# Split load of the edge-source indices, and a reworked tail of the second stage: output accumulators preloaded with residual plus bias, and the last block's third layer moved to another PSUM bank

A Trainium2 kernel in raw Bass, reviewed for correctness before it was run.

## The reference

~~~python
import numpy as np
import jax
import jax.numpy as jnp
def _softmax(x, axis=-1):
    return jax.nn.softmax(x, axis=axis)
def _gelu(x):
    return jax.nn.gelu(x, approximate=True)
def _silu(x):
    return jax.nn.silu(x)
def _sigmoid(x):
    return jax.nn.sigmoid(x)
def _layernorm(x, axis=-1, eps=1e-05):
    m = jnp.mean(x, axis=axis, keepdims=True)
    v = jnp.var(x, axis=axis, keepdims=True)
    return (x - m) / jnp.sqrt(v + eps)
def _scatter_add(tgt, idx, src, axis=0):
    return tgt.at[idx].add(src)
def _segment_sum(src, seg, n):
    return jax.ops.segment_sum(src, seg, n)
kernel_name = 'mk_gnn_resnorm_d2_gnn_r32_81ebd7'
def setup_inputs(seed: int=0):
    np.random.seed(seed)
    _w = jnp.asarray
    def _rec_inputs():
        import jax
        import jax.numpy as jnp
        _gk = jax.random.key(seed)
        x = -0.0002117 + 1 * jax.random.normal(jax.random.fold_in(_gk, 1), (3125, 256), jnp.float32)
        _s = jax.random.randint(jax.random.fold_in(_gk, 2), (25000,), 0, 3125, jnp.int32)
        _d = jax.random.randint(jax.random.fold_in(_gk, 3), (25000,), 0, 3125, jnp.int32)
        _loop = jnp.arange(3125, dtype=jnp.int32)
        src = jnp.concatenate([_s, _d, _loop])
        dst = jnp.concatenate([_d, _s, _loop])
        _o = jnp.argsort(dst, stable=True)
        src = src[_o]
        dst = dst[_o]
        edge_attr_64 = 0.000279952 + 1.00013 * jax.random.normal(jax.random.fold_in(_gk, 12), (53125, 64), jnp.float32)
        edge_weight = jax.random.uniform(jax.random.fold_in(_gk, 14), (53125,), jnp.float32, 0.0, 0.03125)
        return (x, src, dst, edge_attr_64, edge_weight)
    x, src, dst, edge_attr_64, edge_weight = _rec_inputs()
    def _L0_gnn_setup():
        import jax, jax.numpy as jnp
        import numpy as np
        N_NODES = 3125
        N_EDGES = 100000
        DIM = 256
        LEAKY_SLOPE = 0.2
        EPS = 1e-12
        key = jax.random.key(seed)
        ks = jax.random.split(key, 8)
        embeddings = jax.random.normal(ks[0], (N_NODES, DIM), dtype=jnp.float32)
        edge_src = jax.random.randint(ks[1], (N_EDGES,), 0, N_NODES, dtype=jnp.int32)
        edge_dst = jax.random.randint(ks[2], (N_EDGES,), 0, N_NODES, dtype=jnp.int32)
        edge_val = jax.random.uniform(ks[3], (N_EDGES,), dtype=jnp.float32) / 32.0
        scale = 1.0 / np.sqrt(DIM)
        W1 = jax.random.normal(ks[4], (DIM, DIM), dtype=jnp.float32) * scale
        b1 = jax.random.normal(ks[5], (DIM,), dtype=jnp.float32) * 0.01
        W2 = jax.random.normal(ks[6], (DIM, DIM), dtype=jnp.float32) * scale
        b2 = jax.random.normal(ks[7], (DIM,), dtype=jnp.float32) * 0.01
        return {'embeddings': embeddings, 'edge_src': edge_src, 'edge_dst': edge_dst, 'edge_val': edge_val, 'W1': W1, 'b1': b1, 'W2': W2, 'b2': b2}
    _L0_gnn_all = _L0_gnn_setup()
    _L0_gnn_in = {k: v for k, v in _L0_gnn_all.items() if k in ('W1', 'b1', 'W2', 'b2')}
    del _L0_gnn_all
    def _L1_gnn_setup():
        import jax, jax.numpy as jnp
        import numpy as np
        N = 3125
        E = 10000
        CIN = 256
        EDIM = 64
        EEMB = 256
        H = 1024
        LN_EPS = 1e-05
        def _ln(x, g, b):
            m = jnp.mean(x, axis=-1, keepdims=True)
            v = jnp.var(x, axis=-1, keepdims=True)
            return (x - m) * jax.lax.rsqrt(v + LN_EPS) * g + b
        key = jax.random.key(seed)
        ks = jax.random.split(key, 16)
        def w(k, i, o):
            return (jax.random.normal(k, (i, o), jnp.float32) / np.sqrt(i)).astype(jnp.float32)
        return {'x': jax.random.normal(ks[0], (N, CIN), jnp.float32), 'edge_index': jax.random.randint(ks[1], (2, E), 0, N, dtype=jnp.int64), 'edge_attr': jax.random.normal(ks[2], (E, EDIM), jnp.float32), 'eps': jnp.float32(0.0), 'ee_w1': w(ks[3], EDIM, EEMB), 'ee_b1': jnp.zeros((EEMB,), jnp.float32), 'ee_w2': w(ks[4], EEMB, CIN), 'ee_b2': jnp.zeros((CIN,), jnp.float32), 'w1': w(ks[5], CIN, H), 'b1': jnp.zeros((H,), jnp.float32), 'g1': jnp.ones((H,), jnp.float32), 'be1': jnp.zeros((H,), jnp.float32), 'w2': w(ks[6], H, H), 'b2': jnp.zeros((H,), jnp.float32), 'g2': jnp.ones((H,), jnp.float32), 'be2': jnp.zeros((H,), jnp.float32), 'w3': w(ks[7], H, CIN), 'b3': jnp.zeros((CIN,), jnp.float32), 'bn_g': jnp.ones((CIN,), jnp.float32), 'bn_b': jnp.zeros((CIN,), jnp.float32)}
    _L1_gnn_all = _L1_gnn_setup()
    _L1_gnn_in = {k: v for k, v in _L1_gnn_all.items() if k in ('eps', 'ee_w1', 'ee_b1', 'ee_w2', 'ee_b2', 'w1', 'b1', 'g1', 'be1', 'w2', 'b2', 'g2', 'be2', 'w3', 'b3', 'bn_g', 'bn_b')}
    del _L1_gnn_all
    return {'x': x, 'src': src, 'dst': dst, 'edge_attr_64': edge_attr_64, 'edge_weight': edge_weight, 'L0_gnn_W1': _L0_gnn_in['W1'], 'L0_gnn_b1': _L0_gnn_in['b1'], 'L0_gnn_W2': _L0_gnn_in['W2'], 'L0_gnn_b2': _L0_gnn_in['b2'], 'L1_gnn_eps': _L1_gnn_in['eps'], 'L1_gnn_ee_w1': _L1_gnn_in['ee_w1'], 'L1_gnn_ee_b1': _L1_gnn_in['ee_b1'], 'L1_gnn_ee_w2': _L1_gnn_in['ee_w2'], 'L1_gnn_ee_b2': _L1_gnn_in['ee_b2'], 'L1_gnn_w1': _L1_gnn_in['w1'], 'L1_gnn_b1': _L1_gnn_in['b1'], 'L1_gnn_g1': _L1_gnn_in['g1'], 'L1_gnn_be1': _L1_gnn_in['be1'], 'L1_gnn_w2': _L1_gnn_in['w2'], 'L1_gnn_b2': _L1_gnn_in['b2'], 'L1_gnn_g2': _L1_gnn_in['g2'], 'L1_gnn_be2': _L1_gnn_in['be2'], 'L1_gnn_w3': _L1_gnn_in['w3'], 'L1_gnn_b3': _L1_gnn_in['b3'], 'L1_gnn_bn_g': _L1_gnn_in['bn_g'], 'L1_gnn_bn_b': _L1_gnn_in['bn_b']}
def reference(x, src, dst, edge_attr_64, edge_weight, L0_gnn_W1, L0_gnn_b1, L0_gnn_W2, L0_gnn_b2, L1_gnn_eps, L1_gnn_ee_w1, L1_gnn_ee_b1, L1_gnn_ee_w2, L1_gnn_ee_b2, L1_gnn_w1, L1_gnn_b1, L1_gnn_g1, L1_gnn_be1, L1_gnn_w2, L1_gnn_b2, L1_gnn_g2, L1_gnn_be2, L1_gnn_w3, L1_gnn_b3, L1_gnn_bn_g, L1_gnn_bn_b):
    import jax
    import jax.numpy as jnp
    def _L0_gnn_ref(embeddings, edge_src, edge_dst, edge_val, W1, b1, W2, b2):
        import jax, jax.numpy as jnp
        import numpy as np
        N_NODES = 3125
        N_EDGES = 100000
        DIM = 256
        LEAKY_SLOPE = 0.2
        EPS = 1e-12
        ego_emb = embeddings @ W1.T + b1
        messages = edge_val[:, None] * embeddings[edge_src]
        neighbor_emb = jax.ops.segment_sum(messages, edge_dst, num_segments=embeddings.shape[0])
        interaction_emb = neighbor_emb * embeddings
        side_emb = (neighbor_emb + interaction_emb) @ W2.T + b2
        out = ego_emb + side_emb
        out = jnp.where(out >= 0, out, LEAKY_SLOPE * out)
        norm = jnp.sqrt(jnp.sum(out * out, axis=1, keepdims=True))
        return out / jnp.maximum(norm, EPS)
    def _L1_gnn_ref(x, edge_index, edge_attr, eps, ee_w1, ee_b1, ee_w2, ee_b2, w1, b1, g1, be1, w2, b2, g2, be2, w3, b3, bn_g, bn_b):
        import jax, jax.numpy as jnp
        import numpy as np
        N = 3125
        E = 10000
        CIN = 256
        EDIM = 64
        EEMB = 256
        H = 1024
        LN_EPS = 1e-05
        def _ln(x, g, b):
            m = jnp.mean(x, axis=-1, keepdims=True)
            v = jnp.var(x, axis=-1, keepdims=True)
            return (x - m) * jax.lax.rsqrt(v + LN_EPS) * g + b
        n = x.shape[0]
        sl = jnp.arange(n, dtype=edge_index.dtype)
        ei = jnp.concatenate([edge_index, jnp.stack([sl, sl], axis=0)], axis=1)
        ea = jnp.concatenate([edge_attr, jnp.zeros((n, edge_attr.shape[1]), edge_attr.dtype)], axis=0)
        src, dst = (ei[0], ei[1])
        e = jax.nn.relu(ea @ ee_w1 + ee_b1) @ ee_w2 + ee_b2
        msg = x[src] + e
        agg = jax.ops.segment_sum(msg, dst, num_segments=n)
        h = (1.0 + eps) * x + agg
        h = jax.nn.relu(_ln(h @ w1 + b1, g1, be1))
        h = jax.nn.relu(_ln(h @ w2 + b2, g2, be2))
        y = h @ w3 + b3
        out = x + y
        out = _ln(out, bn_g, bn_b)
        return jax.nn.relu(out)
    edge_index = jnp.stack([src, dst])
    x = _layernorm(x + _L0_gnn_ref(x, src, dst, edge_weight, L0_gnn_W1, L0_gnn_b1, L0_gnn_W2, L0_gnn_b2), axis=-1)
    x = _layernorm(x + _L1_gnn_ref(x, edge_index, edge_attr_64, L1_gnn_eps, L1_gnn_ee_w1, L1_gnn_ee_b1, L1_gnn_ee_w2, L1_gnn_ee_b2, L1_gnn_w1, L1_gnn_b1, L1_gnn_g1, L1_gnn_be1, L1_gnn_w2, L1_gnn_b2, L1_gnn_g2, L1_gnn_be2, L1_gnn_w3, L1_gnn_b3, L1_gnn_bn_g, L1_gnn_bn_b), axis=-1)
    return x
_drawn_inputs = setup_inputs
def setup_inputs(seed=0):
    import zlib
    import numpy as np
    out = dict(_drawn_inputs(seed))
    spreads = {'L1_gnn_ee_b1': (0.0, 0.281),
     'L1_gnn_ee_b2': (0.0, 0.1),
     'L1_gnn_b1': (0.0, 2.0),
     'L1_gnn_g1': (1.0, 0.2),
     'L1_gnn_be1': (0.0, 0.332),
     'L1_gnn_b2': (0.0, 0.1),
     'L1_gnn_g2': (1.0, 0.2),
     'L1_gnn_be2': (0.0, 0.301),
     'L1_gnn_b3': (0.0, 0.1),
     'L1_gnn_bn_g': (1.0, 0.2),
     'L1_gnn_bn_b': (0.0, 0.1)}
    factors = {'edge_weight': 8.0,
     'L0_gnn_b1': 64.0,
     'L0_gnn_W2': 8.0,
     'L0_gnn_b2': 64.0,
     'L0_gnn_W1': 5.928}
    for name, (base, spread) in spreads.items():
        noise = np.random.default_rng([zlib.crc32(name.encode()), seed]).standard_normal(out[name].shape)
        drawn = base * np.exp(spread * noise) if base else spread * noise
        out[name] = jnp.asarray(drawn.astype(out[name].dtype))
    for name, factor in factors.items():
        out[name] = (out[name] * factor).astype(out[name].dtype)
    return out
~~~

## The kernel before

This version passed the check below.

Parts that the change does not touch are left out, as marked.

~~~python
from contextlib import ExitStack
import concourse.bass as bass
from concourse import mybir
F32 = mybir.dt.float32
F32R = mybir.dt.float32r
I32 = mybir.dt.int32
ALU = mybir.AluOpType
ACT = mybir.ActivationFunctionType
AX_X = mybir.AxisListType.X
N, E, D, ED, H = 3125, 53125, 256, 64, 1024
P = 128
BLOCKS = -(-N // P)
TILES = E // N
LAST_ROWS = N - (BLOCKS - 1) * P
LAST_TILES = -(-E // P) - (BLOCKS - 1) * TILES
ROWS_PADDED = BLOCKS * P
EDGES_PADDED = BLOCKS * TILES * P
EDGES = [1, 4]
PAIRS = [(0, 2), (2, 2), (4, 2), (6, 2), (8, 2), (10, 2), (12, 2), (14, 2), (16, 1)]
NP = len(PAIRS)
LAST_PAIRS = LAST_TILES // 2
FIRST_COUNT = 2
LAST_OH = 2
ABSENT_BLOCKS = 4
ABSENT = (BLOCKS - ABSENT_BLOCKS) * P
ZERO_ROW = ROWS_PADDED
assert LAST_TILES % 2 == 0
LEAD = 3
FIRST_HELD = 4
HELD_PAIRS = 3
EDGE_LEAD = 2
AHEAD = 4
ENDING = 3
CHUNKS = [(0, 6), (6, 6), (12, 5)]
KD = D // 128
KH = H // 128
ROWS, LOW = 33, 32
LN_EPS = 1e-5
NORM_EPS = 1e-12
SLOPE = 0.2
SUMS = 10
NEAR_TOLD = [1, 4, SUMS - 1]
SUMS_TOLD = [3, SUMS - 1]
# ... lines 44 to 47 left out
LANES, WINDOW = 1, 2
WINDOWS = 2
HALF = P // 2
# ... lines 51 to 129 left out
OH_SLOTS = TILES + 2 * EDGES[-1]
OH_GROUPS = [(0, 0), (1, 1), (2, 3), (4, 5), (6, 8), (9, 9)]
OH_FIRST = [3, 4, 1, 2, 5]
# ... lines 133 to 181 left out
def gnn_program(nc, x, xT, src, dst, weight, attrT, w1T, w2T, bias01, bias02, eps_in, ee_w1, ee_b1row, ee_b1,
                ee_w2, ee_b2, m_w1, m_b1, m_g1, m_be1, m_w2, m_b2, m_g2, m_be2, m_w3, m_b3, bn_g, bn_b,
                ident_in, out):
    x1_dram = nc.dram_tensor("x1_dram", (ROWS_PADDED, D), F32).ap()
    hbase_dram = nc.dram_tensor("hbase_dram", (ROWS_PADDED, D), F32).ap()
    table_dram = nc.dram_tensor("table_dram", (ROWS_PADDED + 1, 2 * D), F32).ap()
    with ExitStack() as keep:
        def sb(name, shape, dt, ctx=keep):
            return ctx.enter_context(nc.sbuf_tensor(name, shape, dt))
        def psum(name, shape, ctx):
            return ctx.enter_context(nc.psum_tensor(name, shape, F32))
        def sem(name, ctx=keep):
            return ctx.enter_context(nc.semaphore(name))
# ... lines 195 to 205 left out
        with ExitStack() as ca:
# ... lines 207 to 268 left out
            sa("spare1", [P, 232], F32)
            stores_base = nc.sbuf_base
            x1 = [sa(f"x1_{n}", [P, D], F32) for n in range(2)]
            table = [sa(f"table{n}", [P, 2, D], F32R) for n in range(2)]
            hb = [sa(f"hb{n}", [P, D], F32) for n in range(2)]
            ps_sum = [psum(f"ps_sum{n}", [P, 512], ca) for n in range(2)]
            ps_e = [psum(f"ps_e{n}", [P, 512], ca) for n in range(3)]
            ps_t = psum("ps_t", [128, 512], ca)
            ps_d = psum("ps_d", [P, 512], ca)
            ps_w = psum("ps_w", [P, 512], ca)
            consts = ma("consts")
            edges_in = ma("edges_in")
            src_in, weight_in, we1_in = ma("src_in"), ma("weight_in"), ma("we1_in")
            idx_ready = [ma(f"idx_ready{c}") for c in range(3)]
            attr_in = [ma(f"attr_in{c}") for c in range(3)]
            gathered = [ma(f"gathered{j}") for j in range(TILES)]
            issued = ma("issued")
            xs_in, xr_in, xT_in = ma("xs_in"), ma("xr_in"), ma("xT_in")
            late_xs_in, late_xT_in = ma("late_xs_in"), ma("late_xT_in")
            late_xr_in = [ma(f"late_xr_in{n}") for n in range(2)]
            pool_ready = ma("pool_ready")
            ones_row = ma("ones_row")
            prep = ma("prep")
            bad_ready, bad_total, level_ready = ma("bad_ready"), ma("bad_total"), ma("level_ready")
            rel_ready = ma("rel_ready")
# ... lines 294 to 317 left out
            DD = 11
            DA = 5
            X_READ, TABLE_MADE, HB_MADE = 4, 10, 11
            N_CONST = 16 * 12
            OPENED = range(1, BLOCKS - 2)
# ... lines 323 to 374 left out
        with ExitStack() as cb:
# ... lines 376 to 421 left out
            assert nc.sbuf_base <= stores_base
            ps_s = psum("ps_s", [P, 512], cb)
            ps_z = [psum(f"ps_z{n}", [P, 2, 512], cb) for n in range(2)]
            ps_tr = psum("ps_tr", [128, 2, 512], cb)
            ps_y = psum("ps_y", [P, 512], cb)
            consts2, norms_in = m2("consts2"), m2("norms_in")
            bias_in = [m2(f"bias_in{layer}") for layer in range(3)]
            w_high, w_copied, w_ready = m2("w_high"), m2("w_copied"), m2("w_ready")
            w3_lows = m2("w3_lows")
            prep2 = m2("prep2")
            z_open = [[m2(f"z_open{n}_{half}") for half in range(2)] for n in range(2)]
            y_open = m2("y_open")
            banks_written = m2("banks_written")
            rebased = m2("rebased")
            last_high = m2("last_high")
            split_high = [m2(f"split_high{n}") for n in range(2)]
            idx2_ready = [m2(f"idx2_ready{c}") for c in range(3)]
            got = [m2(f"got{j}") for j in range(TILES)]
            hb_in, x1_in, x1_last_in = m2("hb_in"), m2("x1_in"), m2("x1_last_in")
            oh2_ready = m2("oh2_ready")
            sum_done = m2("sum_done")
            h_half, h_ready = m2("h_half"), m2("h_ready")
            h_summed, window_open, carried = m2("h_summed"), m2("window_open"), m2("carried")
            window_lanes = m2("window_lanes")
            h_turned = m2("h_turned")
# ... lines 447 to 458 left out
            FIRST_Z, LATE_Z = 5, 6
            AHEAD_GROUPS = 3
            SPLIT_SUM = 3
            LATE = 1
            LATE_SUM = 6
            LAST_SUM = SUMS - 1
            FEW_AHEAD, MORE_AHEAD = 4, 13
            LN = 5
            FIN = 11
# ... lines 468 to 471 left out
            N_SPLIT = len(pieces)
            LAYER_1, LAYER_2 = 2 * KD, 2 * (KD + KH)
            FIRST_HALVES = LAYER_1 + KH
# ... lines 475 to 480 left out
            LAST = BLOCKS - 1
# ... lines 482 to 501 left out
                    return (a2, a1)[layer]
                return (a1, a2)[layer]
            def z_of(layer, p):
                return ps_z[0] if layer == 1 and isinstance(p, int) and p == LAST else ps_z[layer]
        block = keep.enter_context(nc.Block())
        @block.sync
        def _(sp):
            def load_attr(n, c):
                j, m = CHUNKS[c]
                sp.nop(nofuse=True)
                sp.dma_start(attr[0:ED, j * P:(j + m) * P],
                             attrT[:, bass.ds((n * TILES + j) * P, m * P)]).then_inc(attr_in[c], 16)
            sp.dma_start(src_all[:, :], src).then_inc(src_in, 16)
            sp.dma_start(dst_i[:, :, :].rearrange("p b j -> p (b j)"), dst).then_inc(edges_in, 16)
            sp.dma_start(w_sb[:, :], weight).then_inc(weight_in, 16)
            sp.dma_start(we1[0:ED, :], ee_w1).then_inc(we1_in, 16)
            sp.dma_start(we1[ED:ED + 1, :], ee_b1row).then_inc(we1_in, 16)
            load_attr(0, 0)
            sp.dma_start(ident[:, :], ident_in).then_inc(consts, 16)
            sp.dma_start(b0_raw[:, 0, :], bias01).then_inc(consts, 16)
            sp.dma_start(b0_raw[:, 1, :], bias02).then_inc(consts, 16)
            sp.dma_start(r0[:, :], ee_b1).then_inc(consts, 16)
            sp.dma_start(eb2[:, :], ee_b2).then_inc(consts, 16)
            sp.dma_start(eps_raw[:, :], eps_in).then_inc(consts, 16)
            for k in range(KD):
                sp.dma_start(w1T_sb[:, k, :], w1T[k * 128:(k + 1) * 128, :]).then_inc(consts, 16)
                sp.dma_start(w2T_sb[:, k, :], w2T[k * 128:(k + 1) * 128, :]).then_inc(consts, 16)
                sp.dma_start(we2[:, k, :], ee_w2[k * 128:(k + 1) * 128, :]).then_inc(consts, 16)
            def load_w1(k):
                sp.dma_start(w1_raw[:, one(k), :], piece(m_w1, k, 128)).then_inc(w_in, 16)
            def load_w2(k):
# ... lines 533 to 536 left out
            def load_weight_part(b, part):
# ... lines 538 to 541 left out
                if b == FIRST_COUNT + TILES + 2:
                    sp.wait_ge(s_turned, turns_at(TILES))
                    sp.dma_start(bias_0[:, cols], m_b1[:, cols]).then_inc(bias_in[0], 16)
                if b == FIRST_COUNT + TILES + 3:
                    tile, source = ((g1, m_g1), (be1, m_be1), (g2, m_g2), (be2, m_be2))[part]
# ... lines 547 to 598 left out
            def second_stage():
# ... lines 600 to 603 left out
                def load_x1(p, b):
                    wait(sp, fin, FIN * (p - 1) + X1_READ)
                    sp.nop(nofuse=True)
                    sp.dma_start(x1f[:, :], rows(x1_dram, b)).then_inc(x1_in, 16)
                def store(p, b):
                    sp.wait_ge(fin, FIN * (p + 1))
                    sp.nop(nofuse=True)
                    if is_last(b):
# ... lines 612 to 614 left out
                def load_bias(layer):
                    tile, source = ((bias_0, m_b1), (bias_12[:, 0:H], m_b2), (bias_12[:, H:H + D], m_b3))[layer]
                    sp.dma_start(tile[:, :], source).then_inc(bias_in[layer], 16)
                def load_norms():
                    for tile, source in ((bng, bn_g), (bnb, bn_b)):
# ... lines 620 to 633 left out
                def near():
# ... lines 635 to 640 left out
                    sp.nop(nofuse=True)
                    sp.dma_start(hbx[:, :], rows(x1_dram, block_at(LAST))).then_inc(x1_last_in, 16)
                    load_x1(LAST - 1, block_at(LAST - 1))
                    for p in range(LAST - 2, BLOCKS):
# ... lines 645 to 718 left out
                    store(b, 0)
                general_block(0)
                with sp.Fori(1, BLOCKS) as b:
                    general_block(b)
                second_general()
            sp.wait_ge(out_stored, 16 * BLOCKS)
        @block.gpsimd
        def _(pool):
            pool.iota(lane[:, :], [[1, ABSENT_BLOCKS * P]], base=-P, channel_multiplier=0,
                      allow_small_or_imprecise_dtypes=True).then_inc(pool_ready, 1)
            pool.iota(base[:, :], [[P, BLOCKS], [0, TILES]], base=0, channel_multiplier=0,
                      allow_small_or_imprecise_dtypes=True).then_inc(pool_ready, 1)
            pool.wait_ge(src_in, 16)
            def stage_idx(n, c):
                j0, m = CHUNKS[c]
                pool.tensor_copy(idx[c][:, :], src_all[:, tile_cols(n, j0, m)]).then_inc(idx_ready[c], 1)
            def gather_chunk(q, c):
                j0, m = CHUNKS[c]
                pool.wait_ge(idx_ready[c], q + 1)
                pool.nop(nofuse=True)
                for j in range(j0, j0 + m):
                    if j % 2 == 0:
                        pool.wait_ge(message, NP * q + j // 2 + 1)
                        pool.nop(nofuse=True)
                    pool.indirect_dma_start(
                        out=raw[:, j, :], out_offset=None, in_=x,
                        in_offset=bass.IndirectOffsetOnAxis(ap=idx[c][:, j - j0:j - j0 + 1], axis=0),
                    ).then_inc(gathered[j], 16)
            for j in range(TILES):
                pool.indirect_dma_start(
                    out=raw[:, j, :], out_offset=None, in_=x,
                    in_offset=bass.IndirectOffsetOnAxis(ap=src_all[:, j:j + 1], axis=0),
                    engine_sem=issued,
                ).then_inc(gathered[j], 16)
            pool.wait_ge(level_ready, 1)
            lvl = pool.value_load(level[0:1, 0:1])
            def near_gathers(q):
                for j in range(LAST_TILES if is_last(q) else TILES):
                    if j % 2 == 0 and q >= FIRST_HELD:
                        pool.wait_ge(edge_net, NP * q + j // 2 - EDGE_LEAD)
                    if j % 2 == 0:
                        pool.wait_ge(message, NP * (q - 1) + j // 2 + 1 + (HELD_PAIRS if q >= FIRST_HELD else 0))
                        pool.nop(nofuse=True)
                    pool.indirect_dma_start(
                        out=raw[:, j, :], out_offset=None, in_=x,
                        in_offset=bass.IndirectOffsetOnAxis(
                            ap=src_all[:, q * TILES + j:q * TILES + j + 1], axis=0),
# ... lines 766 to 785 left out
            def second_stage():
                def stage_idx(n, c):
                    j0, m = CHUNKS[c]
                    pool.tensor_copy(idx2[c][:, :], src_all[:, tile_cols(n, j0, m)]).then_inc(idx2_ready[c], 1)
                def gather_chunk(path, q, c):
                    j0, m = CHUNKS[c]
# ... lines 792 to 863 left out
        def _(pe):
# ... lines 865 to 869 left out
            lvl = pe.value_load(level[0:1, 0:1])
            pe.wait_ge(we1_in, 32)
            def edge_layer(q, k, start=0):
                j0, m = PAIRS[k]
# ... lines 874 to 878 left out
                mm.then_inc(edge_net, 1)
            def add_tile(bank, j, slot, start, stop):
                pe.matmul(ps_sum[bank][:, :], oh[:, slot, :], msg[:, j, 0, :], start=start, stop=False,
                          skip_group_check=True)
                return pe.matmul(ps_sum[bank][:, :], oh[:, slot, :], msg[:, j, 1, :], start=False, stop=stop,
                                 skip_group_check=True)
            def near_step(path, b, c, bank):
                _, j0, m = path.steps[c]
                first, last = near_sum_steps(b)[0], near_sum_steps(b)[-1]
# ... lines 888 to 1040 left out
            def second_stage():
# ... lines 1042 to 1114 left out
                def turn_h(path, b):
# ... lines 1116 to 1119 left out
                    mm.then_inc(h_turned, 1)
                def three(acc, left, right, stop):
                    for a, b in ((0, 0), (0, 1), (1, 0)):
                        mm = pe.matmul(acc, left[a], right[b], start=False, stop=stop and a == 1,
# ... lines 1124 to 1152 left out
                                pe.wait_ge(a_ready[0], 2 * b + k // 4 + 1)
                            for a in range(2):
                                pe.matmul(ps_z[1][:, n, :], a1[:, a, k, :], w[:, k, cols], start=False, stop=False,
                                          skip_group_check=True)
                    else:
                        for k in range(first, end):
                            mm = pe.matmul(ps_z[1][:, n, :], a1[:, 0, k, :], w[:, k, cols], start=False,
                                           stop=k == KH - 1, skip_group_check=True)
                        if end == KH:
                            mm.then_inc(z_done[1], 1)
                def layer3(b, half):
                    if half == 0:
                        pe.wait_ge(y_open, b + 1)
                    pe.wait_ge(a_ready[1], 2 * b + half + 1)
                    for k in range(half * KH // 2, (half + 1) * KH // 2):
                        mm = three(ps_y[:, 0:D], [a_of(1, b)[:, a, k, :] for a in range(2)],
                                   [w[:, k, :] for w in (w3_high, w3_low)], k == KH - 1)
                    if half == 1:
                        mm.then_inc(y_done, 1)
                def turn_z(path, layer, b, half, free=None):
                    if free:
                        pe.wait_ge(relu_out[free[0]], 2 * free[1] + half + 1)
                    elif layer == 0:
                        pe.wait_ge(hT_ready, b + 1)
                        wait(pe, relu_out[1], 2 * (b - 1) + half + 1)
# ... lines 1178 to 1272 left out
                def last_blocks(path):
# ... lines 1274 to 1279 left out
                    for half in range(2):
                        turn_z(path, 0, LAST, half, (1, LAST - 2))
                    layer2(LAST - 1, 1, FIRST_Z, KH)
                    layer2(LAST, 0, 0, LATE_Z)
                    for half in range(2):
                        turn_z(path, 1, LAST - 1, half, (0, LAST))
                    layer2(LAST, 0, LATE_Z, KH)
                    layer2(LAST, 1)
                    layer3(LAST - 1, 0)
                    layer3(LAST - 1, 1)
                    for half in range(2):
                        turn_z(path, 1, LAST, half, (1, LAST - 1))
                    pe.wait_ge(y_open, BLOCKS)
                    for quarter in range(4):
                        pe.wait_ge(a_ready[1], 2 * LAST + quarter + 1)
                        for k in range(2 * quarter, 2 * quarter + 2):
                            mm = three(ps_y[:, 0:D], [a2[:, a, k, :] for a in range(2)],
                                       [w[:, k, :] for w in (w3_high, w3_low)], k == KH - 1)
                    mm.then_inc(y_done, 1)
                def near_program(path):
                    first_block(path)
                    for i in range(1, LATE + 1):
                        late_iteration(path, i)
                    with pe.Fori(LATE + 1, BLOCKS - 2) as i:
                        iteration(path, i)
                    iteration(path, LAST - 1)
                    last_blocks(path)
                def general_program():
                    enter((dd, DD * BLOCKS))
# ... lines 1309 to 1349 left out
        def _(act):
            act.wait_ge(prep, 2)
            act.activation(warm[:, :], ln_eps[:, :], ACT.Sqrt)
            act.wait_ge(weight_in, 16)
            act.wait_ge(level_ready, 1)
            lvl = act.value_load(level[0:1, 0:1])
# ... lines 1356 to 1392 left out
            def open_edge(b):
                after(act, dd_of, b - 1, HB_MADE)
                act.activation(ps_w[:, 0:D], eb2[:, :], ACT.Copy).then_inc(w_open, 1)
            def read_counts(chain, first, bank):
                cols = slice(first * P, (first + 2) * P)
                act.activation(counts[chain][:, cols], bank[:, D:2 * D], ACT.Copy).then_inc(counts_copied, 1)
                if chain == 1:
                    act.wait_ge(counts_copied, 2 - first // 2)
# ... lines 1401 to 1516 left out
            def second_stage():
                def enter():
                    for layer in range(3):
                        act.wait_ge(bias_in[layer], 16)
                    act.wait_ge(banks_written, 1)
                    act.wait_ge(consts2, 64)
                def open_z(layer, b, n):
                    wait(act, zn_ready[layer][n], b)
                    source = (bias_0, bias_12)[layer]
                    act.activation(ps_z[layer][:, n, :], source[:, n * 512:(n + 1) * 512], ACT.Copy)\
                       .then_inc(z_open[layer][n], 1)
                def open_y(b):
                    wait(act, fin, FIN * (b - 1) + 1)
                    act.activation(ps_y[:, 0:D], bias_12[:, H:H + D], ACT.Copy).then_inc(y_open, 1)
                def open_window(p):
                    wait(act, carried, p - WINDOWS)
                    act.activation(ps_y[:, D:2 * D], lane[:, 0:D], ACT.Copy, scale=0.0).then_inc(window_open, 1)
                def h_high(b):
                    act.wait_ge(h_turned, b + 1)
# ... lines 1536 to 1566 left out
                def finish_std(b, n):
                    act.wait_ge(fin, FIN * b + (3, 9)[n])
                    act.activation(fm[:, 2 + n:3 + n], fm[:, 1:2] if n == 0 else fm[:, 5:6], ACT.Sqrt,
                                   bias=ln_eps[:, :]).then_inc(fstd, 1)
# ... lines 1571 to 1603 left out
                def late_iteration(i):
                    if i == 1:
                        act.wait_ge(bias_in[2], 16)
                    h_high(i)
                    if i + 1 == WINDOWS:
# ... lines 1609 to 1628 left out
                def last_relu():
                    def high_quarter(quarter):
                        ks = slice(2 * quarter, 2 * quarter + 2)
                        act.wait_ge(relu_out[1], 2 * LAST + quarter + 1)
                        act.activation(a2[:, 0, ks, :], aF[1][:, ks, :], ACT.Copy).then_inc(last_high, 1)
                    act.wait_ge(z_done[1], 2 * BLOCKS)
                    for k in range(KH):
# ... lines 1636 to 1639 left out
                        if k % 2 == 1:
                            ins.then_inc(relu_out[1], 1)
                        if k == 5:
                            finish_std(LAST - 1, 0)
                            high_quarter(2)
                    high_quarter(3)
                def open_last(n):
                    act.wait_ge(zn_ready[0][n], BLOCKS)
                    act.activation(z_of(1, LAST)[:, n, :], bias_12[:, n * 512:(n + 1) * 512], ACT.Copy)\
                       .then_inc(z_open[1][n], 1)
                def last_blocks():
                    h_high(LAST)
                    open_y(LAST - 1)
                    finish_std(LAST - 2, 0)
                    finish_std(LAST - 2, 1)
                    deviation(0, LAST)
                    normalize(0, LAST, (1, LAST - 2))
                    open_last(0)
                    relu(0, LAST, 0)
                    relu(0, LAST, 1)
                    open_last(1)
                    deviation(1, LAST - 1)
                    normalize(1, LAST - 1, (0, LAST))
                    relu(1, LAST - 1, 0)
                    relu(1, LAST - 1, 1)
                    deviation(1, LAST)
                    normalize(1, LAST, (1, LAST - 1))
                    open_y(LAST)
                    last_relu()
                    finish_std(LAST - 1, 1)
                    finish_std(LAST, 0)
                    finish_std(LAST, 1)
                def first_block():
                    act.wait_ge(bias_in[0], 64)
                    act.wait_ge(w_ready, 1)
                    open_z(0, 0, 0)
                    act.wait_ge(w_ready, 2)
                    open_z(0, 0, 1)
                    h_high(0)
                    weight_highs(4, KD + KH - 2)
# ... lines 1680 to 1682 left out
                    act.wait_ge(w_ready, 7)
                    act.wait_ge(bias_in[1], 16)
                    open_z(1, 0, 0)
                    act.wait_ge(consts2, 64)
# ... lines 1687 to 1735 left out
        def _(dve):
# ... lines 1737 to 1765 left out
            dve.wait_ge(prep, n_prep + 1)
            dve.tensor_tensor(level[:, :], holds[:, 0:1], holds[:, 1:2], ALU.add).then_inc(level_ready, 1)
            dve.wait_ge(level_ready, 1)
            dve.wait_ge(weight_in, 16)
            lvl = dve.value_load(level[0:1, 0:1])
            def constants():
                dve.wait_ge(consts, N_CONST)
                dve.tensor_scalar(r0[:, :], r0[:, :], 0.0, None, ALU.max).then_inc(prep, 1)
                dve.memset(bias0[:, :].bitcast(F32), 0.0).then_inc(prep, 1)
                dve.memset(bias1[:, :].bitcast(F32), 0.0).then_inc(prep, 1)
                dve.memset(lane_ones[:, :], 1.0).then_inc(prep, 1)
                dve.tensor_tensor(b0_all[:, :], b0_raw[:, 0, :], b0_raw[:, 1, :], ALU.add).then_inc(prep, 1)
                dve.wait_ge(prep, n_prep + 6)
                dve.tensor_copy(ones0[:, :], lane_ones[:, :]).then_inc(prep, 1)
# ... lines 1780 to 1783 left out
                dve.tensor_tensor(bias0[LOW:ROWS, :], b0_all[LOW:ROWS, :], bias0[LOW:ROWS, :].bitcast(F32),
                                  ALU.subtract).then_inc(bias0_ready, 1)
                dve.tensor_tensor(bias1[LOW:ROWS, :], eb2[LOW:ROWS, :], bias1[LOW:ROWS, :].bitcast(F32),
                                  ALU.subtract).then_inc(bias0_ready, 1)
                dve.tensor_scalar(eps_t[:, :], eps_raw[:, :], 2.0, None, ALU.add).then_inc(prep, 1)
                dve.wait_ge(prep, n_prep + 12)
            def near_oh(path, b, c, half=None):
# ... lines 1791 to 2007 left out
            def second_stage():
# ... lines 2009 to 2016 left out
                def direct_lows(first, end):
                    for n in range(first, end):
                        whole, high_part, low_part = pieces[n]
                        dve.wait_ge(w_high, n + 1)
                        dve.tensor_tensor(low_part, whole, high_part.bitcast(F32), ALU.subtract).then_inc(w3_lows, 1)
                def weight_lows_from_copies(first, end):
                    for m in range(first, end):
                        piece_at, half = half_of(m)
                        whole, _, low_part = (flat(part, half) for part in pieces[piece_at])
                        dve.wait_ge(w_copied, m + 1)
                        dve.tensor_tensor(low_part, whole, half_bank(m), ALU.subtract).then_inc(w_ready, 1)
                rel2 = rel[:, :, :].rearrange("p b j -> p (b j)")
                dst2 = dst_f[:, :, :].rearrange("p b j -> p (b j)")
# ... lines 2030 to 2053 left out
                def take_h(b, steps, loaded, windows=True):
# ... lines 2055 to 2057 left out
                    if isinstance(loaded, int) and loaded == 0:
                        dve.wait_ge(absent_added, 1)
                        dve.wait_ge(dd_end[-1], DD)
                        dve.tensor_tensor(h[:, :], ps_s[:, 0:D], hb_at(LAST, 0)[:, :], ALU.add).then_inc(h_ready, 1)
                        return
                    if windows and behind_window(b):
                        dve.wait_ge(carried, b - WINDOWS)
                    dve.tensor_tensor(h[:, :], ps_s[:, 0:D], hbx[:, :], ALU.add).then_inc(h_half, 1)
                    dve.wait_ge(h_half, loaded)
                    if not (windows and has_window(b)):
                        dve.tensor_tensor(h[:, :], ps_s[:, D:2 * D], h[:, :], ALU.add).then_inc(h_ready, 1)
                        return
                    dve.tensor_tensor(h[:, :], ps_s[:, D:2 * D], h[:, :], ALU.add).then_inc(h_summed, 1)
                    dve.wait_ge(h_summed, b - WINDOWS + 1)
                    dve.wait_ge(y_done, b - 1)
                    dve.tensor_tensor(h[HALF:P, :], ps_y[HALF:P, D:2 * D], h[HALF:P, :], ALU.add)\
                       .then_inc(h_ready, 1)
# ... lines 2075 to 2082 left out
                def stats(layer, b, n):
                    dve.wait_ge(z_done[layer], 2 * b + n + 1)
                    dve.bn_stats(bs[layer][:, n, :], z_of(layer, b)[:, n, :]).then_inc(ln[layer], 1)
                def aggregate(out_, in_, s, value):
                    dve.wait_ge(s, value)
                    dve.nop(nofuse=True)
# ... lines 2089 to 2096 left out
                def normalize(layer, b, free=None):
# ... lines 2098 to 2104 left out
                    dve.tensor_scalar(zn[:, 512:H], z_of(layer, b)[:, 1, :], m[:, 0:1], m[:, 3:4], ALU.subtract,
                                      ALU.mult).then_inc(zn_ready[layer][1], 1)
                def split(layer, b, half):
                    a = a_of(layer, b)
                    if layer == 0 and half == 0 and isinstance(b, int) and b == 0:
                        dve.wait_ge(x1_stored, 16 * BLOCKS)
                    if a is not (a1, a2)[layer]:
                        if layer == 0:
                            dve.wait_ge(y_done, LAST - 1)
                        else:
                            dve.wait_ge(z_done[1], 2 * LAST)
                    elif layer == 0:
                        wait(dve, z_done[1], 2 * b)
                    else:
                        wait(dve, y_done, b)
                    ks = slice(4 * half, 4 * half + 4)
                    dve.wait_ge(relu_out[layer], 2 * b + half + 1)
# ... lines 2122 to 2125 left out
                def last_split(quarter):
                    ks = slice(2 * quarter, 2 * quarter + 2)
                    if quarter < 2:
                        dve.wait_ge(z_done[1], 2 * BLOCKS)
                        dve.wait_ge(relu_out[1], 2 * LAST + quarter + 1)
                        dve.tensor_copy(a2[:, 0, ks, :], aF[1][:, ks, :]).then_inc(split_high[1], 1)
                        dve.wait_ge(split_high[1], 2 * LAST + quarter + 1)
                    else:
                        dve.wait_ge(last_high, quarter - 1)
                    dve.tensor_tensor(a2[:, 1, ks, :], aF[1][:, ks, :], a2[:, 0, ks, :].bitcast(F32), ALU.subtract)\
                       .then_inc(a_ready[1], 1)
                def step(b, n, ins):
                    ins.then_inc(fin, 1)
                    dve.wait_ge(fin, FIN * b + n)
                def x1_of(b):
                    return hbx if isinstance(b, int) and b == LAST else x1f
                def finish1(b):
                    dve.wait_ge(y_done, b + 1)
                    if x1_of(b) is hbx:
                        dve.wait_ge(x1_last_in, 16)
                    else:
                        dve.wait_ge(x1_in, 16 * (b + 1))
                    step(b, 1, dve.tensor_tensor(t[:, :], ps_y[:, 0:D], x1_of(b)[:, :], ALU.add))
                    step(b, 2, dve.bn_stats(fs[:, :], t[:, :]))
                    aggregate(fm[:, 0:2], fs[:, :], fin, FIN * b + 2)
                    dve.wait_ge(fin, FIN * b + 3)
                    dve.scalar_tensor_tensor(t[:, :], t[:, :], fm[:, 0:1], bng[:, :], ALU.subtract, ALU.mult)\
                       .then_inc(fin, 1)
                def finish2(b, first=5, end=10):
                    if first == 5:
                        dve.wait_ge(fstd, 2 * b + 1)
                        step(b, 5, dve.reciprocal(fm[:, 6:7], fm[:, 2:3]))
                        step(b, 6, dve.scalar_tensor_tensor(v[:, :], t[:, :], fm[:, 6:7], bnb[:, :], ALU.mult,
                                                            ALU.add))
                    if end == 10:
                        step(b, 7, dve.scalar_tensor_tensor(v[:, :], v[:, :], 0.0, x1_of(b)[:, :], ALU.max, ALU.add))
                        step(b, 8, dve.bn_stats(fs[:, :], v[:, :]))
                        aggregate(fm[:, 4:6], fs[:, :], fin, FIN * b + 8)
                def finish3(b):
                    dve.wait_ge(fstd, 2 * b + 2)
                    step(b, 10, dve.reciprocal(fm[:, 7:8], fm[:, 3:4]))
                    wait(dve, out_stored, 16 * b)
                    dve.tensor_scalar(res[:, :], v[:, :], fm[:, 4:5], fm[:, 7:8], ALU.subtract, ALU.mult)\
                       .then_inc(fin, 1)
                def iteration(path, i):
                    if exists(i - 2):
                        finish1(i - 2)
                    if exists(i + 1) and exists(i):
# ... lines 2174 to 2236 left out
                    aggregate(mv[layer][:, 0:2], bs[layer][:, :, :], ln[layer], LN * b + 2)
                    norm_scalars(layer, b)
                def last_blocks():
                    finish1(LAST - 2)
                    h_low(LAST)
                    finish2(LAST - 2)
                    stats(1, LAST - 1, 0)
                    finish3(LAST - 2)
                    stats(0, LAST, 0)
                    stats(0, LAST, 1)
                    scalars(0, LAST)
                    normalize(0, LAST, (1, LAST - 2))
                    split(0, LAST, 0)
                    stats(1, LAST - 1, 1)
                    aggregate(mv[1][:, 0:2], bs[1][:, :, :], ln[1], LN * (LAST - 1) + 2)
                    split(0, LAST, 1)
                    norm_scalars(1, LAST - 1)
                    normalize(1, LAST - 1, (0, LAST))
                    stats(1, LAST, 0)
                    split(1, LAST - 1, 0)
                    split(1, LAST - 1, 1)
                    stats(1, LAST, 1)
                    scalars(1, LAST)
                    normalize(1, LAST, (1, LAST - 1))
                    finish1(LAST - 1)
                    last_split(0)
                    last_split(1)
                    finish2(LAST - 1, 5, 7)
                    last_split(2)
                    finish2(LAST - 1, 7, 10)
                    last_split(3)
                    finish3(LAST - 1)
                    finish1(LAST)
                    finish2(LAST)
                    finish3(LAST)
                def first_block(path):
                    take_h(0, SUMS, 0)
                    weight_lows_from_copies(2, 3)
                    h_low(0)
                    weight_lows_from_copies(3, 6)
                    stats(0, 0, 0)
                    near_oh(path, 1, OH_FIRST[0])
                    stats(0, 0, 1)
                    scalars(0, 0)
                    normalize(0, 0)
# ... lines 2282 to 2304 left out
                def general_program():
                    enter()
                    weight_lows(0, N_SPLIT)
                    dve.wait_ge(norms_in, 32)
                    dve.tensor_scalar(dst_f[:, :, :], dst_f[:, :, :], float(ROWS_PADDED), None, ALU.add).then_inc(rebased, 1)
                    dve.wait_ge(rebased, 1)
                    def general_block(b):
# ... lines 2312 to 2377 left out
def kernel(**inputs):
# ... lines 2379 to 2382 left out
    for name, a in build_arrays(inputs).items():
        arrays[f"in_{name}"] = a
        args.append(nc.dram_tensor(f"in_{name}", a.shape, mybir.dt.from_np(a.dtype), kind="ExternalInput").ap())
    args.append(nc.dram_tensor("out", (N, D), F32, kind="ExternalOutput").ap())
# ... lines 2387 to 2389 left out
~~~

## The change

The source-index load is cut in two, so that the first block's gathers can start after 17 columns instead of the whole table. In the last two blocks of the near path, VectorE preloads the output accumulator with `x1 + b3`, and the third layer accumulates onto it. The separate residual add after the matmuls then disappears and `bn_stats` reads PSUM directly. The last block accumulates in `ps_s`, which is free by then, so its third layer need not wait for the previous block's result to be read out of `ps_y`.

~~~diff
--- before.py
+++ after.py
@@ -277,9 +277,10 @@
             ps_d = psum("ps_d", [P, 512], ca)
             ps_w = psum("ps_w", [P, 512], ca)
             consts = ma("consts")
             edges_in = ma("edges_in")
-            src_in, weight_in, we1_in = ma("src_in"), ma("weight_in"), ma("we1_in")
+            first_src_in, src_in = ma("first_src_in"), ma("src_in")
+            weight_in, we1_in = ma("weight_in"), ma("we1_in")
             idx_ready = [ma(f"idx_ready{c}") for c in range(3)]
             attr_in = [ma(f"attr_in{c}") for c in range(3)]
             gathered = [ma(f"gathered{j}") for j in range(TILES)]
             issued = ma("issued")
@@ -430,8 +431,9 @@
             w3_lows = m2("w3_lows")
             prep2 = m2("prep2")
             z_open = [[m2(f"z_open{n}_{half}") for half in range(2)] for n in range(2)]
             y_open = m2("y_open")
+            y_based = m2("y_based")
             banks_written = m2("banks_written")
             rebased = m2("rebased")
             last_high = m2("last_high")
             split_high = [m2(f"split_high{n}") for n in range(2)]
@@ -510,14 +512,15 @@
                 j, m = CHUNKS[c]
                 sp.nop(nofuse=True)
                 sp.dma_start(attr[0:ED, j * P:(j + m) * P],
                              attrT[:, bass.ds((n * TILES + j) * P, m * P)]).then_inc(attr_in[c], 16)
-            sp.dma_start(src_all[:, :], src).then_inc(src_in, 16)
+            sp.dma_start(src_all[:, 0:TILES], src[:, 0:TILES]).then_inc(first_src_in, 16)
             sp.dma_start(dst_i[:, :, :].rearrange("p b j -> p (b j)"), dst).then_inc(edges_in, 16)
             sp.dma_start(w_sb[:, :], weight).then_inc(weight_in, 16)
             sp.dma_start(we1[0:ED, :], ee_w1).then_inc(we1_in, 16)
             sp.dma_start(we1[ED:ED + 1, :], ee_b1row).then_inc(we1_in, 16)
             load_attr(0, 0)
+            sp.dma_start(src_all[:, TILES:BLOCKS * TILES], src[:, TILES:BLOCKS * TILES]).then_inc(src_in, 16)
             sp.dma_start(ident[:, :], ident_in).then_inc(consts, 16)
             sp.dma_start(b0_raw[:, 0, :], bias01).then_inc(consts, 16)
             sp.dma_start(b0_raw[:, 1, :], bias02).then_inc(consts, 16)
             sp.dma_start(r0[:, :], ee_b1).then_inc(consts, 16)
@@ -727,9 +730,9 @@
             pool.iota(lane[:, :], [[1, ABSENT_BLOCKS * P]], base=-P, channel_multiplier=0,
                       allow_small_or_imprecise_dtypes=True).then_inc(pool_ready, 1)
             pool.iota(base[:, :], [[P, BLOCKS], [0, TILES]], base=0, channel_multiplier=0,
                       allow_small_or_imprecise_dtypes=True).then_inc(pool_ready, 1)
-            pool.wait_ge(src_in, 16)
+            pool.wait_ge(first_src_in, 16)
             def stage_idx(n, c):
                 j0, m = CHUNKS[c]
                 pool.tensor_copy(idx[c][:, :], src_all[:, tile_cols(n, j0, m)]).then_inc(idx_ready[c], 1)
             def gather_chunk(q, c):
@@ -749,8 +752,9 @@
                     out=raw[:, j, :], out_offset=None, in_=x,
                     in_offset=bass.IndirectOffsetOnAxis(ap=src_all[:, j:j + 1], axis=0),
                     engine_sem=issued,
                 ).then_inc(gathered[j], 16)
+            pool.wait_ge(src_in, 16)
             pool.wait_ge(level_ready, 1)
             lvl = pool.value_load(level[0:1, 0:1])
             def near_gathers(q):
                 for j in range(LAST_TILES if is_last(q) else TILES):
@@ -1161,9 +1165,12 @@
                         if end == KH:
                             mm.then_inc(z_done[1], 1)
                 def layer3(b, half):
                     if half == 0:
-                        pe.wait_ge(y_open, b + 1)
+                        if isinstance(b, int) and b == LAST - 1:
+                            pe.wait_ge(y_based, 1)
+                        else:
+                            pe.wait_ge(y_open, b + 1)
                     pe.wait_ge(a_ready[1], 2 * b + half + 1)
                     for k in range(half * KH // 2, (half + 1) * KH // 2):
                         mm = three(ps_y[:, 0:D], [a_of(1, b)[:, a, k, :] for a in range(2)],
                                    [w[:, k, :] for w in (w3_high, w3_low)], k == KH - 1)
@@ -1288,13 +1295,13 @@
                     layer3(LAST - 1, 0)
                     layer3(LAST - 1, 1)
                     for half in range(2):
                         turn_z(path, 1, LAST, half, (1, LAST - 1))
-                    pe.wait_ge(y_open, BLOCKS)
+                    pe.wait_ge(y_based, 2)
                     for quarter in range(4):
                         pe.wait_ge(a_ready[1], 2 * LAST + quarter + 1)
                         for k in range(2 * quarter, 2 * quarter + 2):
-                            mm = three(ps_y[:, 0:D], [a2[:, a, k, :] for a in range(2)],
+                            mm = three(ps_s[:, 0:D], [a2[:, a, k, :] for a in range(2)],
                                        [w[:, k, :] for w in (w3_high, w3_low)], k == KH - 1)
                     mm.then_inc(y_done, 1)
                 def near_program(path):
                     first_block(path)
@@ -1648,9 +1655,8 @@
                     act.activation(z_of(1, LAST)[:, n, :], bias_12[:, n * 512:(n + 1) * 512], ACT.Copy)\
                        .then_inc(z_open[1][n], 1)
                 def last_blocks():
                     h_high(LAST)
-                    open_y(LAST - 1)
                     finish_std(LAST - 2, 0)
                     finish_std(LAST - 2, 1)
                     deviation(0, LAST)
                     normalize(0, LAST, (1, LAST - 2))
@@ -1663,9 +1669,8 @@
                     relu(1, LAST - 1, 0)
                     relu(1, LAST - 1, 1)
                     deviation(1, LAST)
                     normalize(1, LAST, (1, LAST - 1))
-                    open_y(LAST)
                     last_relu()
                     finish_std(LAST - 1, 1)
                     finish_std(LAST, 0)
                     finish_std(LAST, 1)
@@ -2150,16 +2155,34 @@
                     aggregate(fm[:, 0:2], fs[:, :], fin, FIN * b + 2)
                     dve.wait_ge(fin, FIN * b + 3)
                     dve.scalar_tensor_tensor(t[:, :], t[:, :], fm[:, 0:1], bng[:, :], ALU.subtract, ALU.mult)\
                        .then_inc(fin, 1)
+                def base_y(b):
+                    if b == LAST - 1:
+                        dve.wait_ge(bias_in[2], 16)
+                        dve.wait_ge(x1_in, 16 * LAST)
+                        bank = ps_y
+                    else:
+                        dve.wait_ge(x1_last_in, 16)
+                        bank = ps_s
+                    dve.tensor_tensor(bank[:, 0:D], x1_of(b)[:, :], bias_12[:, H:H + D], ALU.add).then_inc(y_based, 1)
+                def finish1_based(b):
+                    bank = ps_s if b == LAST else ps_y
+                    dve.wait_ge(y_done, b + 1)
+                    dve.bn_stats(fs[:, :], bank[:, 0:D]).then_inc(fin, 2)
+                    aggregate(fm[:, 0:2], fs[:, :], fin, FIN * b + 2)
+                    dve.wait_ge(fin, FIN * b + 3)
+                    dve.scalar_tensor_tensor(t[:, :], bank[:, 0:D], fm[:, 0:1], bng[:, :], ALU.subtract, ALU.mult)\
+                       .then_inc(fin, 1)
                 def finish2(b, first=5, end=10):
                     if first == 5:
                         dve.wait_ge(fstd, 2 * b + 1)
                         step(b, 5, dve.reciprocal(fm[:, 6:7], fm[:, 2:3]))
                         step(b, 6, dve.scalar_tensor_tensor(v[:, :], t[:, :], fm[:, 6:7], bnb[:, :], ALU.mult,
                                                             ALU.add))
+                    if end >= 8 and first <= 7:
+                        step(b, 7, dve.scalar_tensor_tensor(v[:, :], v[:, :], 0.0, x1_of(b)[:, :], ALU.max, ALU.add))
                     if end == 10:
-                        step(b, 7, dve.scalar_tensor_tensor(v[:, :], v[:, :], 0.0, x1_of(b)[:, :], ALU.max, ALU.add))
                         step(b, 8, dve.bn_stats(fs[:, :], v[:, :]))
                         aggregate(fm[:, 4:6], fs[:, :], fin, FIN * b + 8)
                 def finish3(b):
                     dve.wait_ge(fstd, 2 * b + 2)
@@ -2245,29 +2268,32 @@
                     stats(0, LAST, 0)
                     stats(0, LAST, 1)
                     scalars(0, LAST)
                     normalize(0, LAST, (1, LAST - 2))
+                    base_y(LAST - 1)
                     split(0, LAST, 0)
                     stats(1, LAST - 1, 1)
                     aggregate(mv[1][:, 0:2], bs[1][:, :, :], ln[1], LN * (LAST - 1) + 2)
                     split(0, LAST, 1)
                     norm_scalars(1, LAST - 1)
                     normalize(1, LAST - 1, (0, LAST))
+                    base_y(LAST)
                     stats(1, LAST, 0)
                     split(1, LAST - 1, 0)
                     split(1, LAST - 1, 1)
                     stats(1, LAST, 1)
                     scalars(1, LAST)
                     normalize(1, LAST, (1, LAST - 1))
-                    finish1(LAST - 1)
+                    finish1_based(LAST - 1)
                     last_split(0)
                     last_split(1)
                     finish2(LAST - 1, 5, 7)
                     last_split(2)
-                    finish2(LAST - 1, 7, 10)
+                    finish2(LAST - 1, 7, 8)
                     last_split(3)
+                    finish2(LAST - 1, 8, 10)
                     finish3(LAST - 1)
-                    finish1(LAST)
+                    finish1_based(LAST)
                     finish2(LAST)
                     finish3(LAST)
                 def first_block(path):
                     take_h(0, SUMS, 0)
~~~

## The check

The check is the build for the chip, then a run in the instruction-level simulator with its race detector on. The run must end, and the outputs must be finite and agree with the reference within bounds. The ways it can end:

A. it passes
B. a data race: two accesses to the same memory (SBUF, PSUM or DRAM) that nothing orders, a PSUM bank conflict among them
C. a semaphore race: a wait that different increments can meet, or an increment or clear that is not ordered with a wait and can change what the wait sees
D. deadlock or hang: instructions wait on each other for ever, whether the build finds the cycle, the simulator stops, or the run times out
E. NaN or inf turns up in an output or on the way
F. wrong values: finite, but they differ from the reference by more than the check allows
G. a read of memory that was never written or still holds another tile's data, or an access out of bounds
H. the build refuses the kernel: no space, an operand or instruction that the hardware rules do not allow, or a check of the builder such as low-precision accumulation
I. the chip stops the program with an error

## The review, before the run

**Written bits of `ps_s` (riskiest).** The last block's matmuls use `start=False` on data that VectorE wrote. The Trainium skill's PSUM page says that engine writes leave the written bits alone, and that a matmul without the start flag adds only where the bit is set. `take_h(LAST)` reads both `ps_s[:, 0:D]` and `ps_s[:, D:2*D]`, so the block sum wrote all 512 columns. The later matmuls cover only `0:D`, so they add. The sum's own matmuls are among the omitted lines. A second start on the other half would clear the bits; a single 512-wide output, as in `add_tile`, would not.

**Order on `ps_s`.** The last PE sum comes before `take_h(LAST)`, which precedes DVE `last_blocks`. `base_y(LAST)` writes, PE waits `y_based, 2`, and DVE reads after `y_done` reaches BLOCKS. No visible PE or ACT access to `ps_s` falls between.

**Order on `ps_y`.** `finish1(LAST - 2)` waits `y_done` and then its own `fin` step, so the old contents are read before `base_y(LAST - 1)` writes. The window columns `D:2*D` are consumed in `take_h(LAST)`, earlier on DVE. PE waits `y_based, 1` before `layer3(LAST - 1, 0)`. The special case needs an int `b == LAST - 1`, which the Fori loops never pass.

**`y_open` counts.** ACT now opens blocks 0 to LAST-2, which makes LAST-1 increments. The remaining PE waits go up to `b + 1 = LAST - 1`. `y_based` gets 1 then 2, from DVE alone.

**`fin` counts.** `finish1_based` gives +2, +1 and +1, which is 4 as before. `finish2` gives 5 to 9 and `finish3` gives 10 and 11, so FIN = 11 holds. The calls (5,7), (7,8), (8,10) run steps 5-6, then 7, then 8-9; the default call runs each once. The aggregate's wait for `FIN * b + 2` also covers the previous block's final increment, so `v` and `t` are safe to reuse.

**An increment of 2 on a compute instruction.** `.then_inc(fin, 2)` is unusual, as every other visible compute increment is 1. `then_inc` takes a value, and no wait needs to observe +1 in these two blocks. A builder refusal is possible but not likely.

**Removed ACT waits.** `open_y(LAST)` used to hold `last_relu` until `finish1(LAST - 1)`, which protected `aF[1]` from being overwritten while `split(1, LAST - 1)` read it. The order survives on PE. `layer3(LAST - 1, 1)` waits `a_ready[1]` at 2*LAST, and the `turn_z(path, 1, LAST, ...)` that feeds `last_relu` comes after it. `a2` is still guarded by `act.wait_ge(z_done[1], 2 * BLOCKS)`.

**Deadlock.** `base_y(LAST - 1)` waits `x1_in` at 16*LAST. That load needs `fin` from `finish2(LAST - 2)`, earlier on DVE. The SP load of `hbx` stands before it and should need only `take_h(LAST)`, though its wait is not shown. ACT's stop at `k == 5` needs `finish1_based(LAST - 1)`, which needs `layer3(LAST - 1)` and the first `y_based`. No cycle found.

**Source indices.** TILES = 17 and BLOCKS = 25, so the two loads cover columns 0:17 and 17:425 without overlap. The first gathers read only `src_all[:, j:j + 1]` for j < 17, behind `first_src_in`. Pool waits `src_in` before any later column. No reader on another engine that waits only `src_in` and uses the first 17 columns is visible. The second load follows `load_attr(0, 0)`, which waits for nothing.

**Operands and numerics.** The DVE write to PSUM is fp32, and both SBUF inputs start at partition 0. The later `scalar_tensor_tensor` has one PSUM tensor input. `bias_in[2]` is waited for. Adding `x1` before instead of after the matmuls changes only fp32 rounding.

**Least trust:** the bits of `ps_s` under `three(ps_s[:, 0:D], ...)`, then the increment of 2.

A 80%, B 5%, C 2%, D 3%, E 1%, F 3%, G 1%, H 4%, I 1%

Forecast: A

## The result

The version passed the check. It also gave the right result on a Trainium2 chip.

## Which parts matter

Each of these was run through the same check:

- the change without its part at lines 514 to 731 (from `sp.dma_start(src_all[:, :], src).then_inc(src_in, 16)`) of the kernel before: passed the check
- the change without its part at lines 753 to 1292 (from `pool.wait_ge(level_ready, 1)`) of the kernel before: failed with a data race ("RaceCondition: Single-core race (core 0) / READ(src_all) without proper synchronization with prior op WRITE(src_all) that updates src_in to 16, but this READ only waited on src_in >= 0. The prior op is SDMA packets on HWDGE queue of SP (qSPDynamicHW) engines 0,1,2,3,4,5,6,7,8,9,10,11,12,13,14,15 (#6 on engine 0). / Prior Instruction I-59 :  SP DMACopy out=[dt.int32@src_all_set+17:[[425, 128], [1, 408]]] in=[dt.int32@in_src_set+17:[[425, 128], [1, 408]]] queue=qSPDynamicHW mode=Copy oob_is_err=True cce_op=AluOpType.bypass single_packet=False ant_dge_preco")

## Why

**Source indices.** The table is 25 × 17 = 425 columns. SP loads columns 0:17 under `first_src_in` and 17:425 under `src_in`. The first gathers read `src_all[:, j:j + 1]` for j below 17 behind `pool.wait_ge(first_src_in, 16)`. Everything later on Pool stands behind the new `pool.wait_ge(src_in, 16)`.

A run decides this. With the part at lines 753 to 1292 left out, that second wait is gone. The detector then reports a read of `src_all` that "only waited on src_in >= 0" against the write `src_all_set+17:[[425, 128], [1, 408]]`, which is the second load. The message as printed does not name the reader.

The run without lines 514 to 731 has one whole load again and Pool waiting on `src_in` at both places. It passed, so the split is not needed for correctness, and the new tail holds without it.

**PE waits on the seeds.** ACT no longer opens `ps_y` for the last two blocks, so `y_open` ends two lower, at LAST - 1 by the review's count. PE therefore waits `y_based, 1` before `layer3(LAST - 1, 0)` and `y_based, 2` before the last block's third layer. Only DVE increments it, once in each `base_y`, so 2 means that both seeds are written. Waiting for 1 in the second place would not cover the seed in `ps_s`; the order would then rest on other PE waits, such as the one on `a_ready[1]` in `layer3(LAST - 1, 0)`, which `split(1, LAST - 1, 0)` raises after `base_y(LAST)` in DVE's code order (not run).

Had PE kept `y_open`, its wait for b + 1 = LAST would never be met, since by that count nothing raises `y_open` past LAST - 1. The left-out run at 753 to 1292 also restored those waits, but the race was reported first. That hang is not run on its own.

**Bank reuse.** On DVE, `finish1(LAST - 2)` reads `ps_y[:, 0:D]` and waits on its own `fin` step before `base_y(LAST - 1)` writes there. `finish1_based(LAST - 1)` reads it after `y_done`. The last block goes to `ps_s`, whose sum `take_h` reads on the same engine before `base_y(LAST)`. Seeding `ps_y` at that early point for the last block as well would have overwritten block LAST - 1's seed or result (not run).

**Written bits.** `three(...)` uses `start=False` onto data that VectorE wrote, so the bits of `ps_s[:, 0:D]` must already be set. `take_h` reads all 512 columns of that sum, which fits bits left set by earlier matmuls. The matmuls that write it are in lines left out above. The correct values in the simulator and on the chip support this.

**Counts on `fin`.** `bn_stats` adds 2 in place of the two former steps, then `aggregate` and the scaling add one each, which gives 4. `finish2` brings it to 9 and `finish3` to 11 = FIN. The calls (5, 7), (7, 8), (8, 10) run step 7 exactly once. Had the old condition `end == 10` still governed step 7, the middle call would have done nothing.

**`aF[1]` without `open_y(LAST)`.** `turn_z(path, 1, LAST, ...)` follows `layer3(LAST - 1, 1)`, which waits for `a_ready[1]` at 2 × LAST, given by the second split. The wait in `last_relu` that closes this is among the lines left out. No run isolates it; the race detector raised nothing.

## On a chip

This version also gave the right result on a Trainium2 chip, so the pass is backed by one chip run, though one right run does not show that every order of events is safe. The Trainium skill's PSUM page says that the written bits persist from earlier kernels and that a wrong assumption about them gives wrong numbers with no error; for this kernel the comparison of values speaks to that.

## The review in hindsight

The forecast was right. The steps that decided it were the columns of the two loads set against Pool's two waits, the `y_open` and `y_based` counts, and the sum of `fin` to 11. The review also looked for what the removed `open_y(LAST)` had been protecting and found another path on PE, which a check of the new lines alone would have missed.

Its statement "Pool waits `src_in` before any later column" is confirmed from the other side: without that wait the run fails on exactly the second load's columns. The doubt about `.then_inc(fin, 2)` is closed by the build accepting it.

There is one small gap. The claim that the last sum on PE ends before `take_h(LAST)` is stated without a line; the wait that shows it is among the lines left out.

## What to carry to other kernels

When one load is split in two so that a reader can start after the first part, give each part its own semaphore and find, for every later reader, the wait that covers its columns; here the run without Pool's second wait was reported as a race. When a seed moves from one engine to another, recount the old semaphore as well as the new one, and ask what else the removed wait was ordering. Before accumulating without the start flag onto data that VectorE wrote, check that earlier matmuls set the written bits of those columns in every quadrant the output touches, and that no later matmul with the start flag in the same bank and quadrants has cleared them.
